# A change to a kernel

A Trainium2 kernel in raw Bass. Each change is traced through the code before it is run; then its result is given, and at the end why.

## The inputs

The reference program's inputs, by name, type and shape:

~~~text
x: float32 [8, 512, 256]
ctx_768: float32 [8, 512, 192]
g_xattn: float32 [1]
g_ffn: float32 [1]
L0_xattn_Wq: float32 [256, 256]
L0_xattn_bq: float32 [256]
L0_xattn_Wk: float32 [192, 256]
L0_xattn_bk: float32 [256]
L0_xattn_Wv: float32 [192, 256]
L0_xattn_bv: float32 [256]
L0_xattn_Wo: float32 [256, 256]
L0_xattn_bo: float32 [256]
L0_ffn_gate_weight: float32 [8, 256]
L0_ffn_w1: float32 [8, 1024, 256]
L0_ffn_b1: float32 [8, 1024]
L0_ffn_w2: float32 [8, 256, 1024]
L0_ffn_b2: float32 [8, 256]
~~~

## The kernel

This version passes the check below. Parts that the changes do not touch are left out, as marked.

~~~python
from contextlib import ExitStack
import concourse.bass as bass
from concourse import mybir
F32 = mybir.dt.float32
F32R = mybir.dt.float32r
I32 = mybir.dt.int32
ALU = mybir.AluOpType
ACT = mybir.ActivationFunctionType
AX_X = mybir.AxisListType.X
P = 128
BATCH, SEQ, DIM = 8, 512, 256
CTX = 192
TOKENS = BATCH * SEQ
HEADS, HDIM = 16, 16
CLAMP = 10000.0
EXPERTS, HIDDEN = 8, 1024
EPS = 1e-5
KEPT_FROM = 4 * 256 * 6 - 1
KT = DIM // P
TT = SEQ // P
GROUP = 4
GROUPS = HEADS // GROUP
VW = HDIM + 1
ROWS = 1 + 3 * HDIM
KEPT = 1 + 2 * HDIM
# ... lines 26 to 31 stand in the diff
    eng.wait_ge(sem, value)
class Names:
    def __init__(self, nc, ctx):
        self.nc, self.ctx = nc, ctx
    def sb(self, name, shape, dt=F32, side=None):
        return self.ctx.enter_context(self.nc.sbuf_tensor(name, shape, dt, side=side))
    def ps(self, name, shape):
        return self.ctx.enter_context(self.nc.psum_tensor(name, shape, F32))
    def sem(self, name):
        return self.ctx.enter_context(self.nc.semaphore(name))
def flat(tile):
    return tile[:].rearrange("p a b -> p (a b)")
# ... lines 44 to 64 stand in the diff
        v_out = [n.sb(f"v_out{i}", [P, TT, HEADS, VW]) for i in range(2)]
        const_rows = n.sb("const_rows", [P, 2, SEQ])
        ps_x = n.ps("ps_x", [P, KT, SEQ])
        ps_q = n.ps("ps_q", [P, KT, SEQ])
        ps_k = n.ps("ps_k", [P, KT, SEQ])
        ps_v = n.ps("ps_v", [P, TT, DIM])
        zeroed = n.sem("a_zeroed")
        const_rows_set = n.sem("a_const_rows_set")
        consts_moved = n.sem("a_consts_moved")
        fills_zeroed = n.sem("a_fills_zeroed")
# ... lines 75 to 81 stand in the diff
        bq_ready = n.sem("a_bq_ready")
        eps_set = n.sem("a_eps_set")
        stats_done = n.sem("a_stats_done")
# ... lines 85 to 88 left out
        xT_ready = n.sem("a_xT_ready")
        q_in_psum = n.sem("a_q_in_psum")
        k_in_psum = n.sem("a_k_in_psum")
        v_in_psum = n.sem("a_v_in_psum")
        q_full_ready = n.sem("a_q_full_ready")
        k_full_ready = n.sem("a_k_full_ready")
        hi_done = n.sem("a_hi_done")
# ... lines 96 to 105 stand in the diff
                pair(bb, False)
# ... lines 107 to 129 stand in the diff
                b = bb * 2 + p
                for name, tile, ready in (("k", k_hl[p], k_split), ("q", q_hl[p], q_split)):
                    sp.wait_ge(ready, b + 1)
                    rows = scratch[name][bass.ds(b, 1)].rearrange("a (k h r) t -> h r (a k) t", k=KT, r=KEPT)
                    for part in range(2):
                        for k in range(KT):
                            sp.dma_start(rows[:, 1 + part * HDIM:1 + (part + 1) * HDIM, k], tile[:, part, k].bitcast(F32)).then_inc(stored[p], 16)
            def store_v(bb, p):
                b = bb * 2 + p
# ... lines 139 to 147 stand in the diff
            with sp.Fori(0, BATCH // 2 - 1) as bb:
                for p in range(2):
                    load_x(bb + 1, p)
                    store_qk(bb, p)
                    load_ctx(bb + 1, p)
                    store_v(bb, p)
            sp.wait_ge(fills_zeroed, 1)
            sp.wait_ge(consts_moved, 48)
            sp.wait_ge(stored[0], STORES)
            for g in range(GROUPS - 1):
                load_qk(sp, scratch, keep, 0, g, first_loaded)
# ... lines 159 to 171 stand in the diff
            for p in range(2):
                pool.memset(ctx_t[p][rest:rest + 1, 1, :], 1.0).then_inc(ones_set, 1)
            pool.wait_ge(ones_set, 2)
            pool.memset(keep["ident"][:], 0.0).then_inc(ident_set, 1)
            pool.wait_ge(ident_set, 1)
# ... lines 177 to 195 stand in the diff
                wait(pe, xT_ready, b)
                for k in range(KT):
                    for t in range(TT):
                        mm = pe.transpose(ps_x[:, k, t * P:(t + 1) * P], xn[p][:, t, k * P:(k + 1) * P], keep["ident"][:])
# ... lines 200 to 226 stand in the diff
                    project(bb, p)
                    if not (last and p == 1):
# ... lines 229 to 241 stand in the diff
                act.wait_ge(stats_done, b * 4 + 4)
                act.activation(std[:], meanvar[:, 1, :], ACT.Sqrt, bias=eps[:, 0:1]).then_inc(std_done, 1)
            def take_x(bb, p):
# ... lines 245 to 251 stand in the diff
                wait(act, k_split, b)
                act.activation(k_full[:], ps_k[:], ACT.Copy).then_inc(k_full_ready, 1)
                act.wait_ge(q_in_psum, b + 1)
                wait(act, q_split, b)
# ... lines 256 to 261 stand in the diff
                    if more:
                        root(bb + p, 1 - p)
# ... lines 264 to 277 stand in the diff
                dve.tensor_tensor(hl[:, 1], full[:], hl[:, 0].bitcast(F32), ALU.subtract).then_inc(done, 1)
            def layer_norm(bb, p):
                b = bb * 2 + p
# ... lines 281 to 286 left out
                for t in range(TT):
                    ins = dve.tensor_scalar(xn[p][:, t, :], x_t[p][:, t, :], meanvar[:, 0, t:t + 1], rstd[:, t:t + 1],
                                            ALU.subtract, ALU.mult)
                ins.then_inc(xn_ready, 1)
            def take(bb, p):
                b = bb * 2 + p
                wait(dve, stored[p], bb * STORES)
                dve.wait_ge(k_full_ready, b + 1)
# ... lines 295 to 309 stand in the diff
                              ("k", keep["k_st"][g], ((0, 1 + HDIM), (1, KEPT)))):
        src = scratch[name][bass.ds(b, 1)].rearrange("a (g k h r) t -> (a g) h r k t", g=GROUPS, k=2, h=2)
        for half in range(2):
            row = half * 64 + 64 - ROWS
            for lo, hi in pieces:
                to = dst[row:row + hi - lo, :, :] if name == "q" else dst[row:row + hi - lo, half:GROUP:2, :]
                sp.dma_start(to.bitcast(F32), src[g, half, lo:hi]).then_inc(loaded, 16)
                row += hi - lo
def mean_variance(dve, tiles, stats, meanvar, done, b):
    size = tiles[0].shape[-1]
    for t, tile in enumerate(tiles):
# ... lines 321 to 324 left out
    dve.tensor_tensor(mean, stats[:, :, 1], stats[:, :, 4], ALU.add)
    dve.tensor_tensor(diff, stats[:, :, 1], stats[:, :, 4], ALU.subtract)
    dve.tensor_tensor(dev, stats[:, :, 2], stats[:, :, 5], ALU.add).then_inc(done, 1)
    dve.wait_ge(done, b * 4 + 2)
    dve.tensor_scalar(mean, mean, 0.5, None, ALU.mult)
    dve.tensor_scalar(dev, dev, 1.0 / size, None, ALU.mult)
    dve.scalar_tensor_tensor(out=diff, in0=diff, scalar=0.25, in1=diff, op0=ALU.mult, op1=ALU.mult).then_inc(done, 1)
    dve.wait_ge(done, b * 4 + 3)
    dve.tensor_tensor(var, dev, diff, ALU.add).then_inc(done, 1)
def reciprocal_root(dve, std, var, newton, done, b):
# ... lines 335 to 337 left out
    dve.tensor_tensor(square, first, first, ALU.mult).then_inc(done, 1)
    dve.wait_ge(done, b * 5 + 2)
    dve.scalar_tensor_tensor(out=scaled, in0=var, scalar=EPS, in1=square, op0=ALU.add, op1=ALU.mult).then_inc(done, 1)
    dve.wait_ge(done, b * 5 + 3)
    dve.tensor_scalar(square, scaled, -0.5, 1.5, ALU.mult, ALU.add).then_inc(done, 1)
    dve.wait_ge(done, b * 5 + 4)
    dve.tensor_tensor(result, first, square, ALU.mult).then_inc(done, 1)
# ... lines 345 to 376 left out
def build_attend(nc, io, scratch, keep):
    with ExitStack() as ctx:
        n_ = Names(nc, ctx)
        ident = keep["ident"]
        q_st, k_st, wo = keep["q_st"], keep["k_st"], keep["wo"]
        v_st = [n_.sb(f"v_st{i}", [P, TT, GROUP, VW]) for i in range(GROUPS)]
        bo_gated = n_.sb("bo_gated", [P, DIM])
        low = n_.sb("low", [P, 2, GROUP * TT])
        low_rows = n_.sb("low_rows", [GROUP * TT, P], F32R)
        probs_T = [keep["w_raw"][:].rearrange("p (j q) -> p j q", j=GROUP)]
# ... lines 387 to 389 left out
        attn = n_.sb("attn", [P, TT, DIM])
        attn_T = n_.sb("attn_T", [P, KT, SEQ])
        x_res = n_.sb("x_res", [P, TT, DIM])
        fits = n_.sb("fits", [P, 3, GROUP * TT])
        xn = n_.sb("xn_b", [P, TT, DIM])
        stats = n_.sb("stats_b", [P, TT, 6])
        moments = n_.sb("moments_b", [P, 10, TT])
        exponent, quarter, half, one = (n_.sb(name, [P, TT]) for name in ("exponent", "quarter", "half", "one"))
        gw_raw = n_.sb("gw_raw", [P, KT, EXPERTS])
        logits_T = n_.sb("logits_T", [P, SEQ])
# ... lines 400 to 405 stand in the diff
        ps_m = n_.ps("ps_m", [P, SEQ])
        consts_set = n_.sem("b_consts_set")
        bo_loaded = n_.sem("b_bo_loaded")
        bo_ready = n_.sem("b_bo_ready")
# ... lines 410 to 429 left out
        gw_loaded = n_.sem("b_gw_loaded")
        gw_hi_done = n_.sem("b_gw_hi_done")
        gw_ready = n_.sem("b_gw_ready")
        o_zeroed = n_.sem("b_o_zeroed")
# ... lines 434 to 449 left out
        def _(sp):
            def load_group(b, g):
# ... lines 452 to 457 left out
                sp.dma_start(v_st[g][:].rearrange("p t h w -> p t (h w)"),
                             src[:, :, g * GROUP * VW:(g + 1) * GROUP * VW]).then_inc(v_loaded[g], 16)
# ... lines 460 to 465 left out
            def batch(b):
# ... lines 467 to 473 left out
                if exists(b):
                    wait(sp, in_psum["x2T"], b * KT)
                    wait(sp, xn_ready, b * 2)
                    sp.dma_start(x_res[:], io["x"][bass.ds(b * SEQ, SEQ), :].rearrange("(t p) d -> p t d", p=P)).then_inc(x_loaded, 16)
            for g in range(GROUPS - 1):
                sp.sem_inc(qk_loaded[g], 128)
            sp.dma_start(gw_raw[:], io["gwT"].rearrange("(k p) e -> p k e", p=P)).then_inc(gw_loaded, 16)
            load_group(0, 0)
            sp.dma_start(bo_gated[:], io["bo"].rearrange("(a n) -> a n", a=1).to_broadcast([P, DIM])).then_inc(bo_loaded, 16)
# ... lines 483 to 488 stand in the diff
        @block.gpsimd
        def _(pool):
            pool.memset(fits[:], 0.0).then_inc(consts_set, 1)
            pool.memset(gw[:].bitcast(F32), 0.0).then_inc(consts_set, 1)
# ... lines 493 to 499 stand in the diff
                first = b * 9
                pool.wait_ge(stats_done, b * 2 + 2)
                wait(pool, xn_ready, b * 2)
                pool.tensor_tensor(diff, stats[:, :, 1], stats[:, :, 4], ALU.subtract)
                pool.tensor_tensor(dev, stats[:, :, 2], stats[:, :, 5], ALU.add)
                pool.tensor_tensor(root, stats[:, :, 1], stats[:, :, 4], ALU.add).then_inc(moment_done, 1)
                pool.wait_ge(moment_done, first + 1)
                pool.tensor_tensor(square, diff, diff, ALU.mult)
                pool.tensor_scalar(spread, dev, 1.0 / DIM, EPS, ALU.mult, ALU.add)
                pool.tensor_scalar(mean, root, 0.5, 0.0, ALU.mult, ALU.add).then_inc(moment_done, 1)
                pool.wait_ge(moment_done, first + 2)
                pool.tensor_tensor(diff, square, quarter[:], ALU.mult).then_inc(moment_done, 1)
                pool.wait_ge(moment_done, first + 3)
                pool.tensor_tensor(var, spread, diff, ALU.add).then_inc(moment_done, 1)
# ... lines 514 to 516 left out
                pool.tensor_tensor(root_2, root, root, ALU.mult).then_inc(moment_done, 1)
                pool.wait_ge(moment_done, first + 6)
                pool.tensor_tensor(scaled, root_2, var, ALU.mult).then_inc(moment_done, 1)
                pool.wait_ge(moment_done, first + 7)
                pool.tensor_tensor(root_2, one[:], scaled, ALU.subtract)
                pool.tensor_tensor(spread, root, half[:], ALU.mult).then_inc(moment_done, 1)
                pool.wait_ge(moment_done, first + 8)
                pool.tensor_tensor(dev, root_2, spread, ALU.mult).then_inc(moment_done, 1)
                pool.wait_ge(moment_done, first + 9)
                pool.tensor_tensor(rstd, root, dev, ALU.add).then_inc(rstd_done, 1)
            with pool.Fori(0, BATCH) as b:
                pool.wait_ge(x_loaded, b * 16 + 16)
                pool.tensor_tensor(x_res[:], x_res[:], bo_gated[:].rearrange("p (a d) -> p a d", a=1)
                                   .to_broadcast([P, TT, DIM]), ALU.add).then_inc(x_biased, 1)
                reciprocal_root(b)
        @block.tensor
        def _(pe):
# ... lines 534 to 591 left out
            def gate_logits(b, i):
                pe.wait_ge(taken["xnT"], b * KT + KT)
                parts = [(x, k) for k in range(KT) for x in (x_hi, x_lo)]
# ... lines 595 to 612 left out
            def batch(b):
                for g in range(GROUPS):
                    ahead = group_after(b, g, 2)
                    for k in range(TT):
# ... lines 617 to 631 left out
                            scores(*ahead, k, 2)
                        if exists(b):
                            scores_T(b, g, k, 3)
# ... lines 635 to 663 stand in the diff
                    wait(dve, in_psum["low"], group_no(b, g) - 1)
                    wait(dve, lows_checked, group_no(b, g) - 1)
                dve.wait_ge(scores_in_psum, 2 * n + u + 1)
                at = (j % 2) * 2 * TT + (j // 2) * TT + 2 * u
                dve.tensor_reduce(low[:, g % 2, at:at + 2], ps_s[u][:], AX_X, ALU.min).then_inc(low_done, 1)
            def check_lows(b, g):
                dve.wait_ge(low_done, group_no(b, g) * 2 * GROUP + 2 * GROUP)
                wait(dve, lows_checked, group_no(b, g))
                dve.scalar_tensor_tensor(out=fits[:, 0, :], in0=low[:, g % 2, :], scalar=FITS, in1=fits[:, 0, :],
                                         op0=ALU.is_le, op1=ALU.add)
                dve.scalar_tensor_tensor(out=fits[:, 1, :], in0=low[:, g % 2, :], scalar=-FITS, in1=fits[:, 1, :],
                                         op0=ALU.is_ge, op1=ALU.add).then_inc(lows_checked, 1)
            def normalise(b, i):
# ... lines 677 to 682 left out
                dve.reciprocal(recip[:], heads[:, :, :, HDIM]).then_inc(recip_done, 1)
# ... lines 684 to 687 left out
                dve.tensor_tensor(attn[:, :, i * GROUP * HDIM:(i + 1) * GROUP * HDIM].rearrange("p t (j d) -> p t j d", j=GROUP),
                                  heads[:, :, :, 0:HDIM],
                                  recip[:].rearrange("p t (j a) -> p t j a", a=1).to_broadcast([P, TT, GROUP, HDIM]),
                                  ALU.mult).then_inc(taken["out"], 1)
            def add_residual(b, i):
# ... lines 693 to 695 left out
                part = x_res[:, 2 * i:2 * i + 2, :]
                dve.scalar_tensor_tensor(out=part, in0=ps_m[:].rearrange("p (t d) -> p t d", t=2),
                                         scalar=keep["tanh_g"][:, 0:1], in1=part,
                                         op0=ALU.mult, op1=ALU.add).then_inc(taken["y"], 1)
# ... lines 700 to 714 left out
            def split(b, i):
# ... lines 716 to 718 left out
                dve.tensor_tensor(x_lo[:, i, at], ps_m[:], x_hi[:, i, at].bitcast(F32), ALU.subtract).then_inc(taken["xnT"], 1)
            def keep_logits(b, i):
                dve.wait_ge(in_psum["pick"], b + 1)
                dve.tensor_scalar(logits[:, :, bass.ds(b * TT, TT)], ps_m[:, 0:TT * EXPERTS].rearrange("p (t e) -> p e t", t=TT),
                                  1.0, None, ALU.mult).then_inc(taken["pick"], 1)
# ... lines 724 to 756 left out
            dve.tensor_reduce(fits_sum[:], fits[:].rearrange("p a n -> p (a n)"), AX_X, ALU.add).then_inc(fits_summed, 1)
# ... lines 758 to 760 left out
        def _(act):
            def exps(b, g, k, heads):
# ... lines 763 to 765 left out
                for j in heads:
                    act.wait_ge(t_in_psum, n * GROUP + j + 1)
                    act.activation(probs_T[k][:, j, :], ps_t[j % 2][:], ACT.Exp, scale=-1.0).then_inc(exp_done, 1)
            def copy_out(b, g):
                act.wait_ge(pv_done, quad_no(b, g, TT - 1) + 1)
                wait(act, in_psum["out"], group_no(b, g))
                act.activation(o_sb[:], ps_o[:], ACT.Copy).then_inc(o_copied, 1)
            def take_lows(b, i):
# ... lines 774 to 776 left out
                act.activation(low_rows[:], ps_m[0:GROUP * TT, 0:P], ACT.Copy, scale=-1.0).then_inc(taken["low"], 1)
            def take_rows(b, i):
                act.wait_ge(in_psum["rows"], b * KT + i + 1)
                wait(act, in_psum["y"], b * 2)
                act.activation(attn_T[:, i, :], ps_m[:], ACT.Copy).then_inc(taken["rows"], 1)
            def take_x2(b, i):
                if isinstance(b, int):
                    act.wait_ge(in_psum["x2T"], b * KT + i + 1)
                act.activation(out_T[:, i, bass.ds(b * SEQ, SEQ)], ps_m[:], ACT.Copy).then_inc(taken["x2T"], 1)
            def take_hi(b, i):
                if isinstance(b, int):
                    act.wait_ge(in_psum["xnT"], b * KT + i + 1)
                act.activation(x_hi[:, i, bass.ds(b * SEQ, SEQ)], ps_m[:], ACT.Copy).then_inc(hi_done, 1)
            def take_logits(b, i):
                act.wait_ge(in_psum["logits"], b + 1)
                wait(act, in_psum["pick"], b)
                act.activation(logits_T[:], ps_m[:], ACT.Copy).then_inc(taken["logits"], 1)
# ... lines 794 to 842 left out
        self.before = b * (PER_BATCH // 2) + at // 2
        self.order = b * PER_BATCH + at
def build_attend_clipped(nc, io, scratch, keep):
    with ExitStack() as ctx:
        n_ = Names(nc, ctx)
# ... lines 848 to 851 left out
        wo = n_.sb("g_wo", [P, GROUPS, DIM])
# ... lines 853 to 864 left out
        zeroed = n_.sem("g_zeroed")
# ... lines 866 to 883 left out
        def _(sp):
            clip = sp.value_load(keep["clip_flag"][0:1, 0:1], min_val=0, max_val=1)
            with sp.If(clip > 0):
                sp.wait_ge(zeroed, 5)
                for j in range(GROUP):
                    sp.dma_start(wo[32 * j:32 * j + HDIM, :, :],
                                 io["Wo"].rearrange("(g h d) n -> h d g n", g=GROUPS, h=GROUP)[j]).then_inc(wo_loaded, 16)
                sp.dma_start(wo[HDIM:HDIM + 1, 0, :], io["bo"].rearrange("(a n) -> a n", a=1)).then_inc(wo_loaded, 16)
# ... lines 892 to 926 left out
        def _(pool):
# ... lines 928 to 934 left out
        def _(pe):
# ... lines 936 to 1020 left out
        def _(dve):
            clip = dve.value_load(keep["clip_flag"][0:1, 0:1], min_val=0, max_val=1)
            with dve.If(clip > 0):
# ... lines 1024 to 1048 left out
                def add_residual(b, units):
                    dve.wait_ge(x_loaded, b * 16 + 16)
                    for i, u in enumerate(units):
                        dve.wait_ge(unit_in_psum, u.order + 1)
                        part = x_res[:, 2 * i:2 * i + 2, :]
# ... lines 1054 to 1078 left out
        def _(act):
# ... lines 1080 to 1123 left out
LEAD = 2
# ... lines 1125 to 1131 left out
def build_experts(nc, io, scratch, keep):
    with ExitStack() as ctx:
        n = Names(nc, ctx)
        ident = keep["ident"]
        x_hi, x_lo, out_T, gw, pick, logits = (keep[name] for name in ("x_hi", "x_lo", "out_T", "gw", "pick", "logits"))
        w_raw, raw_loaded = keep["w_raw"][:], keep["raw_loaded"]
# ... lines 1138 to 1146 left out
        gate = [n.sb(f"gate{i}", [P, SEQ]) for i in range(2)]
# ... lines 1148 to 1154 left out
        zero = n.sb("zero_c", [P, 1])
# ... lines 1156 to 1177 left out
        consts_set = n.sem("c_consts_set")
# ... lines 1179 to 1204 left out
        w_hi_done = n.sem("d_w_hi_done")
# ... lines 1206 to 1230 left out
        def _(sp):
# ... lines 1232 to 1290 left out
        def _(pool):
# ... lines 1292 to 1298 left out
            def split(e, p, half, skip=0):
# ... lines 1300 to 1303 left out
                raw = first_w2 if half == 1 and isinstance(e, int) and e == 0 else w_raw
                hi, lo, raw = weight_views(p, half, raw, slice(skip, HT))
# ... lines 1306 to 1317 left out
        def _(pe):
# ... lines 1319 to 1351 left out
            def first(e, p, c, j):
                pe.wait_ge(gelu_done, tile_no(e, c, j) + 1)
                at = slice(j * P, (j + 1) * P)
                parts = [(w, x, k) for k in range(KT)
# ... lines 1356 to 1439 left out
        def _(act):
            act.wait_ge(consts_set, 6)
            act.sem_inc(gelu_done, RING)
            clip = act.value_load(keep["clip_flag"][0:1, 0:1], min_val=0, max_val=1)
            with act.If(clip > 0):
                with act.Fori(0, BATCH) as b:
# ... lines 1446 to 1449 left out
                    act.activation(logits_T[:], ps_l[:, 0, :], ACT.Copy).then_inc(logits_T_ready, 1)
                    act.activation(out_T[:, :, bass.ds(b * SEQ, SEQ)], ps_x2, ACT.Copy).then_inc(x2T_kept, 1)
# ... lines 1452 to 1462 left out
            for c in range(SEARCH + 1):
                for j in range(HT):
# ... lines 1465 to 1467 left out
                    if c == SEARCH and j == LEAD:
                        act.wait_ge(gates_in_psum, 1)
                        act.activation(gates_T[:].rearrange("p h t -> p (h t)"), ps_h[:, 0, 0:2 * P], ACT.Copy).then_inc(gates_T_ready, 1)
# ... lines 1471 to 1473 left out
            def expert(e, p, loads):
                act.wait_ge(bias_loaded[p], loads * 32)
# ... lines 1476 to 1483 left out
        def _(dve):
            dve.wait_ge(consts_set, 6)
            clip = dve.value_load(keep["clip_flag"][0:1, 0:1], min_val=0, max_val=1)
            with dve.If(clip > 0):
# ... lines 1488 to 1499 left out
                def split(b):
                    at = bass.ds(b * SEQ, SEQ)
                    dve.wait_ge(turned, b + 1)
                    dve.tensor_scalar(x_hi[:, :, at], ps_xn, 1.0, None, ALU.mult).then_inc(hi_done, 1)
                    dve.wait_ge(hi_done, b + 1)
                    dve.tensor_tensor(x_lo[:, :, at], ps_xn, x_hi[:, :, at].bitcast(F32), ALU.subtract).then_inc(lo_done, 1)
                def keep_logits(b):
                    dve.wait_ge(picked, b + 1)
                    dve.tensor_scalar(logits[:, :, bass.ds(b * TT, TT)],
                                      ps_l[:, 1, 0:TT * EXPERTS].rearrange("p (t e) -> p e t", t=TT),
                                      1.0, None, ALU.mult).then_inc(logits_kept, 1)
# ... lines 1511 to 1522 left out
            def split_lead(half, raw):
                hi, lo, raw = weight_views(0, half, raw, slice(0, LEAD))
                dve.wait_ge(raw_loaded[half], 16)
                dve.tensor_copy(hi, raw).then_inc(lead_hi_done, 1)
                dve.wait_ge(lead_hi_done, half + 1)
                dve.tensor_tensor(lo, raw, hi.bitcast(F32), ALU.subtract).then_inc(lead_ready, 1)
# ... lines 1529 to 1536 left out
            def split_lo(at, j):
                dve.wait_ge(h_hi_done, at + 1)
                dve.tensor_tensor(h_lo[:, j % RING, :], gelu[:, j % GELUS, :], h_hi[:, j % RING, :].bitcast(F32),
                                  ALU.subtract).then_inc(h_ready, 1)
# ... lines 1541 to 1544 left out
            dve.tensor_scalar(below[:], logits[:], 0.0, None, ALU.is_lt, ALU.add, accum_out=count[:]).then_inc(counted, 1)
# ... lines 1546 to 1552 left out
            dve.tensor_scalar(sign[:], negative[:], -2.0, 1.0, ALU.mult, ALU.add).then_inc(sign_set, 1)
            dve.tensor_scalar(rank[:], negative[:], float(total - 1 - 2 * KEPT_FROM), float(KEPT_FROM),
                              ALU.mult, ALU.add).then_inc(sign_set, 1)
            split_lo(LEAD, LEAD)
            dve.wait_ge(sign_set, 2)
            dve.tensor_scalar(signed[:], logits[:], sign[:, 0:1], None, ALU.mult).then_inc(candidate_set, 1)
            def search_round(i, slot):
# ... lines 1560 to 1566 left out
                dve.tensor_scalar(change[:], ps_h[:, slot, 0:1], rank[:, 0:1], bit[:, 0:1], ALU.is_gt, ALU.mult).then_inc(sums_read, 1)
# ... lines 1568 to 1578 left out
            dve.tensor_tensor(kth[:], candidate[:].bitcast(F32), sign[:], ALU.mult).then_inc(gate_step, 1)
            dve.wait_ge(gate_step, 1)
            dve.scalar_tensor_tensor(out=below[:], in0=logits[:], scalar=kth[:, 0:1], in1=logits[:],
                                     op0=ALU.is_ge, op1=ALU.mult).then_inc(gate_step, 1)
            dve.wait_ge(gate_step, 2)
            dve.tensor_scalar(signed[:], below[:], keep["tanh_g"][:, 1:2], None, ALU.mult).then_inc(gates_ready, 1)
            def add_chunk(e, p, c, s, order=None):
# ... lines 1586 to 1594 left out
                part = out_T[:, :, bass.ds(c * SEQ, SEQ)]
                dve.tensor_tensor(part, part, gated[:], ALU.add).then_inc(added, 1)
            def add_early(c, order):
# ... lines 1598 to 1604 left out
                part = out_T[:, :, c * SEQ:(c + 1) * SEQ]
                dve.tensor_tensor(part, part, early[c][:], ALU.add).then_inc(added, 1)
# ... lines 1607 to 1631 left out
            expert(EXPERTS - 1, 1)
            add_chunk(EXPERTS - 1, 1, BATCH - 1, 1)
def build(nc, io):
    with ExitStack() as ctx:
        n = Names(nc, ctx)
        keep = {"ident": n.sb("ident", [P, P]), "tanh_g": n.sb("tanh_g", [P, 2]), "clip_flag": n.sb("clip_flag", [P, 1], I32)}
        def scratch_of(name, shape):
            return nc.dram_tensor(name, shape, F32).ap()
        scratch = {
            "q": scratch_of("q_scratch", (BATCH, HEADS * KEPT, SEQ)),
            "k": scratch_of("k_scratch", (BATCH, HEADS * KEPT, SEQ)),
            "v": scratch_of("v_scratch", (BATCH, P, TT * HEADS * VW)),
            "x2": scratch_of("x2_scratch", (TOKENS, DIM)),
            "gates": scratch_of("gates_scratch", (EXPERTS * BATCH, SEQ)),
        }
        keep["w_raw"] = n.sb("w_raw", [P, KT * HIDDEN], F32, "right")
        keep["raw_loaded"] = [n.sem(f"w{i}_raw_loaded") for i in (1, 2)]
        assert GROUP * SEQ == KT * HIDDEN == HT * DIM
        with ExitStack() as loads_ctx:
            loads = Names(nc, loads_ctx)
# ... lines 1652 to 1657 stand in the diff
            keep["out_T"] = n.sb("out_T_acc", [P, KT, TOKENS])
            keep["gw"] = n.sb("gw", [P, KT, P], F32R)
            keep["pick"] = n.sb("pick", [P, EXPERTS])
            keep["logits"] = n.sb("logits", [P, EXPERTS, TILES])
            build_attend(nc, io, scratch, keep)
        build_attend_clipped(nc, io, scratch, keep)
        scratch["x2"] = scratch["x2"].rearrange("(b s) d -> b (s d)", b=BATCH)
        build_experts(nc, io, scratch, keep)
def kernel(**inputs):
# ... lines 1667 to 1670 left out
    attn = {w: a[f"L0_xattn_{w}"] for w in ("Wq", "bq", "Wk", "bk", "Wv", "bv", "Wo", "bo")}
    arrays = {
        "x": a["x"].reshape(TOKENS, DIM),
        "ctxT": a["ctx_768"].transpose(0, 2, 1),
        "g_xattn": a["g_xattn"],
        "g_ffn": a["g_ffn"],
        **attn,
        "bq": attn["bq"].reshape(KT, P).T,
# ... lines 1679 to 1685 left out
    io, feeds = {}, {}
    for name, array in arrays.items():
        feeds[f"in_{name}"] = np.ascontiguousarray(array)
        io[name] = nc.dram_tensor(f"in_{name}", array.shape, mybir.dt.from_np(array.dtype), kind="ExternalInput").ap()
    io["out_T"] = nc.dram_tensor("out_T", (DIM, TOKENS), F32, kind="ExternalOutput").ap()
# ... lines 1691 to 1693 left out
~~~

## The check

Each version is built for the chip and then run in the instruction-level simulator with its race detector on. The run must end, and the outputs must be finite and agree with the reference within bounds. A version can fail by a data race, a semaphore race, a deadlock, NaN or inf, wrong values, a read of memory that it has not written, or a refusal by the build. The simulator fills memory that was never written with NaN and refuses most reads of bytes that still belong to an earlier tile.

## Change 1, to the kernel above

~~~diff
--- before.py
+++ after.py
@@ -26,6 +26,7 @@
 FITS = CLAMP - 104.0
 SUM_LEAST = 0.01
 HT = HIDDEN // P
+STORES = 16 * (2 * 2 * KT + 1)
 def wait(eng, sem, value):
     if isinstance(value, int) and value <= 0:
         return
@@ -44,21 +45,22 @@
 def build_project(nc, io, scratch, keep):
     with ExitStack() as ctx:
         n = Names(nc, ctx)
-        wq = n.sb("wq", [P, KT, DIM])
-        wk = n.sb("wk", [P, KT, DIM])
-        wv = n.sb("wv", [P, KT, DIM])
+        w_raw, w_hi, w_lo = ({w: n.sb(f"{w}_{part}", [P, KT, DIM], dt) for w in ("wk", "wq", "wv")}
+                             for part, dt in (("raw", F32), ("hi", F32R), ("lo", F32R)))
+        zero = n.sb("zero_a", [P, 1])
         bq = n.sb("bq_col", [P, KT])
         bq_scaled = n.sb("bq_scaled", [P, KT])
         gates_in = n.sb("gates_in", [P, 2])
         eps = n.sb("eps_a", [P, 1])
         x_t = [n.sb(f"x_t{i}", [P, TT, DIM]) for i in range(2)]
         ctx_t = [n.sb(f"ctx_t{i}", [P, KT, SEQ]) for i in range(2)]
+        ctx_hi, ctx_lo = ([n.sb(f"ctx_{part}{i}", [P, KT, SEQ], F32R) for i in range(2)] for part in ("hi", "lo"))
         stats = n.sb("stats_a", [P, TT, 6])
         meanvar = n.sb("meanvar_a", [P, 4, TT])
         std = n.sb("std_a", [P, TT])
         newton = n.sb("newton_a", [P, 4, TT])
         xn = [n.sb(f"xn_a{i}", [P, TT, DIM]) for i in range(2)]
-        xn_T = n.sb("xn_T", [P, KT, SEQ])
+        xn_hi, xn_lo = (n.sb(f"xn_{part}", [P, KT, SEQ], F32R) for part in ("hi", "lo"))
         q_full = n.sb("q_full", [P, KT, SEQ])
         k_full = n.sb("k_full", [P, KT, SEQ])
         q_hl, k_hl = ([n.sb(f"{name}_hl{i}", [P, 2, KT, SEQ], F32R) for i in range(2)] for name in ("q", "k"))
@@ -75,7 +77,12 @@
         first_loaded = n.sem("a_first_loaded")
         ones_set = n.sem("a_ones_set")
         ident_set = n.sem("a_ident_set")
-        w_loaded = n.sem("a_w_loaded")
+        w_loaded = {w: n.sem(f"a_{w}_loaded") for w in w_raw}
+        w_hi_done = n.sem("a_w_hi_done")
+        w_split = n.sem("a_w_split")
+        ctx_hi_done = n.sem("a_ctx_hi_done")
+        ctx_split = n.sem("a_ctx_split")
+        xn_hi_done = n.sem("a_xn_hi_done")
         small_loaded = n.sem("a_small_loaded")
         x_loaded = [n.sem(f"a_x_loaded{i}") for i in range(2)]
         ctx_loaded = [n.sem(f"a_ctx_loaded{i}") for i in range(2)]
@@ -96,10 +103,9 @@
         q_split = n.sem("a_q_split")
         k_split = n.sem("a_k_split")
         v_ready = n.sem("a_v_ready")
-        stored = [n.sem(f"a_stored{i}") for i in range(2)]
+        stored = keep["stored"]
         block = ctx.enter_context(nc.Block())
         rest = CTX - P
-        STORES = 16 * (2 * 2 * KT + 1)
         def pairs(eng, pair):
             pair(0, False)
             with eng.Fori(1, BATCH // 2 - 1) as bb:
@@ -107,23 +113,13 @@
             pair(BATCH // 2 - 1, True)
         @block.sync
         def _(sp):
-            sp.dma_start(gates_in[:, 0:1], io["g_xattn"].rearrange("(a b) -> a b", a=1).to_broadcast([P, 1])).then_inc(small_loaded, 16)
-            sp.dma_start(gates_in[:, 1:2], io["g_ffn"].rearrange("(a b) -> a b", a=1).to_broadcast([P, 1])).then_inc(small_loaded, 16)
-            sp.dma_start(bq[:], io["bq"]).then_inc(small_loaded, 16)
-            sp.dma_start(wq[:], io["Wq"].rearrange("(k p) n -> p k n", p=P)).then_inc(w_loaded, 16)
-            sp.dma_start(keep["wo"][:], io["Wo"].rearrange("(k p) n -> p k n", p=P)).then_inc(consts_moved, 16)
-            sp.wait_ge(zeroed, 2)
-            for w, w_in, b_in in ((wk, "Wk", "bk"), (wv, "Wv", "bv")):
-                sp.dma_start(w[:, 0, :], io[w_in][0:P, :]).then_inc(w_loaded, 16)
-                sp.dma_start(w[0:rest, 1, :], io[w_in][P:CTX, :]).then_inc(w_loaded, 16)
-                sp.dma_start(w[rest:rest + 1, 1, :], io[b_in].rearrange("(a n) -> a n", a=1)).then_inc(w_loaded, 16)
             def load_x(bb, p):
                 b = bb * 2 + p
                 wait(sp, xn_ready, b - 1)
                 sp.dma_start(x_t[p][:], io["x"][bass.ds(b * SEQ, SEQ), :].rearrange("(t p) d -> p t d", p=P)).then_inc(x_loaded[p], 16)
             def load_ctx(bb, p):
                 b = bb * 2 + p
-                wait(sp, v_in_psum, b - 1)
+                wait(sp, ctx_split, b - 1)
                 sp.dma_start(ctx_t[p][:, 0, :], io["ctxT"][bass.ds(b, 1), 0:P, :].rearrange("a c t -> (a c) t")).then_inc(ctx_loaded[p], 16)
                 sp.dma_start(ctx_t[p][0:rest, 1, :], io["ctxT"][bass.ds(b, 1), P:CTX, :].rearrange("a c t -> (a c) t")).then_inc(ctx_loaded[p], 16)
             def store_qk(bb, p):
@@ -139,9 +135,22 @@
                 sp.wait_ge(v_ready, b + 1)
                 sp.dma_start(scratch["v"][bass.ds(b, 1), :, :].rearrange("a p n -> p (a n)"),
                              v_out[p][:].rearrange("p t h w -> p (t h w)")).then_inc(stored[p], 16)
-            for p in range(2):
-                load_x(0, p)
-                load_ctx(0, p)
+            def load_with_bias(w, w_in, b_in):
+                sp.dma_start(w_raw[w][:, 0, :], io[w_in][0:P, :]).then_inc(w_loaded[w], 16)
+                sp.dma_start(w_raw[w][0:rest, 1, :], io[w_in][P:CTX, :]).then_inc(w_loaded[w], 16)
+                sp.dma_start(w_raw[w][rest:rest + 1, 1, :], io[b_in].rearrange("(a n) -> a n", a=1)).then_inc(w_loaded[w], 16)
+            load_x(0, 0)
+            sp.wait_ge(zeroed, 2)
+            load_with_bias("wk", "Wk", "bk")
+            load_ctx(0, 0)
+            sp.dma_start(w_raw["wq"][:], io["Wq"].rearrange("(k p) n -> p k n", p=P)).then_inc(w_loaded["wq"], 16)
+            for i, gate in enumerate(("g_xattn", "g_ffn")):
+                sp.dma_start(gates_in[:, i:i + 1], io[gate].rearrange("(a b) -> a b", a=1).to_broadcast([P, 1])).then_inc(small_loaded, 16)
+            sp.dma_start(bq[:], io["bq"]).then_inc(small_loaded, 16)
+            load_with_bias("wv", "Wv", "bv")
+            load_x(0, 1)
+            load_ctx(0, 1)
+            sp.dma_start(keep["wo"][:], io["Wo"].rearrange("(k p) n -> p k n", p=P)).then_inc(consts_moved, 16)
             sp.wait_ge(const_rows_set, 2)
             for i, name in enumerate(("q", "k")):
                 sp.dma_start(scratch[name].rearrange("b (h r) t -> (b h) r t", r=KEPT)[:, 0, :], const_rows[:, i, :]).then_inc(consts_moved, 16)
@@ -159,13 +168,11 @@
             for p in range(2):
                 store_qk(BATCH // 2 - 1, p)
                 store_v(BATCH // 2 - 1, p)
-            for p in range(2):
-                sp.wait_ge(stored[p], STORES * BATCH // 2)
             sp.wait_ge(first_loaded, 128 * (GROUPS - 1))
         @block.gpsimd
         def _(pool):
-            pool.memset(wk[rest:P, 1, :], 0.0).then_inc(zeroed, 1)
-            pool.memset(wv[rest:P, 1, :], 0.0).then_inc(zeroed, 1)
+            for w in ("wk", "wv"):
+                pool.memset(w_raw[w][rest:P, 1, :], 0.0).then_inc(zeroed, 1)
             for p in range(2):
                 pool.memset(ctx_t[p][rest:P, 1, :], 0.0).then_inc(zeroed, 1)
             pool.wait_ge(zeroed, 4)
@@ -177,19 +184,46 @@
             pool.affine_select(out=keep["ident"][:], in_=keep["ident"][:], compare_op=ALU.not_equal, fill=1.0,
                                base=0, pattern=[[-1, P]], channel_multiplier=1).then_inc(ident_set, 1)
             pool.wait_ge(ident_set, 2)
+            pool.memset(zero[:], 0.0).then_inc(ones_set, 1)
+            pool.wait_ge(ones_set, 3)
+            def split_weights(i, w, loads):
+                pool.wait_ge(w_loaded[w], loads * 16)
+                pool.tensor_tensor(w_hi[w][:], w_raw[w][:], zero[:].rearrange("p (a b) -> p a b", a=1).to_broadcast([P, KT, DIM]),
+                                   ALU.add).then_inc(w_hi_done, 1)
+                pool.wait_ge(w_hi_done, i + 1)
+                pool.tensor_tensor(w_lo[w][:], w_raw[w][:], w_hi[w][:].bitcast(F32), ALU.subtract).then_inc(w_split, 1)
+            def split_ctx(bb, p):
+                b = bb * 2 + p
+                pool.wait_ge(ctx_loaded[p], bb * 32 + 32)
+                wait(pool, v_in_psum, b - 1)
+                pool.tensor_tensor(ctx_hi[p][:], ctx_t[p][:], zero[:].rearrange("p (a b) -> p a b", a=1).to_broadcast([P, KT, SEQ]),
+                                   ALU.add).then_inc(ctx_hi_done, 1)
+                pool.wait_ge(ctx_hi_done, b + 1)
+                pool.tensor_tensor(ctx_lo[p][:], ctx_t[p][:], ctx_hi[p][:].bitcast(F32), ALU.subtract).then_inc(ctx_split, 1)
+            split_weights(0, "wk", 3)
+            split_ctx(0, 0)
+            split_weights(1, "wq", 1)
+            split_weights(2, "wv", 3)
             for p in range(2):
                 pool.memset(v_out[p][:], 1.0).then_inc(ones_set, 1)
+            split_ctx(0, 1)
             for i in range(2):
                 pool.memset(const_rows[:, i, :], float(i)).then_inc(const_rows_set, 1)
             for s in range(GROUPS):
                 pool.memset(keep["q_st"][s][:].bitcast(F32), 0.0)
                 ins = pool.memset(keep["k_st"][s][:].bitcast(F32), 0.0)
             ins.then_inc(fills_zeroed, 1)
+            with pool.Fori(1, BATCH // 2) as bb:
+                for p in range(2):
+                    split_ctx(bb, p)
         @block.tensor
         def _(pe):
             pe.wait_ge(ident_set, 2)
-            pe.wait_ge(ones_set, 2)
-            pe.wait_ge(w_loaded, 16 * 7)
+            def product(out, w, x):
+                parts = [(a, b, k) for k in range(KT) for a, b in ((0, 0), (0, 1), (1, 0))]
+                for i, (a, b, k) in enumerate(parts):
+                    mm = pe.matmul(out, w(a, k), x(b, k), start=(i == 0), stop=(i == len(parts) - 1))
+                return mm
             def turn(bb, p):
                 b = bb * 2 + p
                 pe.wait_ge(xn_ready, b + 1)
@@ -200,27 +234,24 @@
                 mm.then_inc(xT_in_psum, 1)
             def project(bb, p):
                 b = bb * 2 + p
-                pe.wait_ge(ctx_loaded[p], bb * 32 + 32)
+                pe.wait_ge(ctx_split, b + 1)
                 wait(pe, k_full_ready, b)
+                wk, wq = ((w_hi[w], w_lo[w]) for w in ("wk", "wq"))
+                ctx_parts, xn_parts = (ctx_hi[p], ctx_lo[p]), (xn_hi, xn_lo)
                 for m in range(KT):
-                    for k in range(KT):
-                        mm = pe.matmul(ps_k[:, m, :], wk[:, k, m * P:(m + 1) * P], ctx_t[p][:, k, :],
-                                       start=(k == 0), stop=(k == KT - 1))
+                    mm = product(ps_k[:, m, :], lambda a, k: wk[a][:, k, m * P:(m + 1) * P], lambda a, k: ctx_parts[a][:, k, :])
                 mm.then_inc(k_in_psum, 1)
                 pe.wait_ge(xT_ready, b + 1)
                 wait(pe, q_full_ready, b * 2)
                 for m in range(KT):
-                    for k in range(KT):
-                        mm = pe.matmul(ps_q[:, m, :], wq[:, k, m * P:(m + 1) * P], xn_T[:, k, :],
-                                       start=(k == 0), stop=(k == KT - 1))
+                    mm = product(ps_q[:, m, :], lambda a, k: wq[a][:, k, m * P:(m + 1) * P], lambda a, k: xn_parts[a][:, k, :])
                 mm.then_inc(q_in_psum, 1)
             def values(bb, p):
                 b = bb * 2 + p
                 wait(pe, v_ready, b)
+                ctx_parts, wv = (ctx_hi[p], ctx_lo[p]), (w_hi["wv"], w_lo["wv"])
                 for t in range(TT):
-                    for k in range(KT):
-                        mm = pe.matmul(ps_v[:, t, :], ctx_t[p][:, k, t * P:(t + 1) * P], wv[:, k, :],
-                                       start=(k == 0), stop=(k == KT - 1))
+                    mm = product(ps_v[:, t, :], lambda a, k: ctx_parts[a][:, k, t * P:(t + 1) * P], lambda a, k: wv[a][:, k, :])
                 mm.then_inc(v_in_psum, 1)
             def pair(bb, last):
                 for p in range(2):
@@ -229,13 +260,10 @@
                         turn(bb + p, 1 - p)
                     values(bb, p)
             turn(0, 0)
+            pe.wait_ge(w_split, 3)
             pairs(pe, pair)
         @block.scalar
         def _(act):
-            act.wait_ge(small_loaded, 48)
-            act.activation(keep["tanh_g"][:], gates_in[:], ACT.Tanh)
-            act.activation(bq_scaled[:], bq[:], ACT.Copy, scale=-(HDIM ** -0.5)).then_inc(bq_ready, 1)
-            act.wait_ge(bq_ready, 1)
             act.wait_ge(eps_set, 1)
             def root(bb, p):
                 b = bb * 2 + p
@@ -245,7 +273,7 @@
                 b = bb * 2 + p
                 act.wait_ge(xT_in_psum, b + 1)
                 wait(act, q_in_psum, b)
-                act.activation(xn_T[:], ps_x[:], ACT.Copy).then_inc(xT_ready, 1)
+                act.activation(xn_hi[:], ps_x[:], ACT.Copy).then_inc(xn_hi_done, 1)
             def take_qk(bb, p):
                 b = bb * 2 + p
                 act.wait_ge(k_in_psum, b + 1)
@@ -256,6 +284,12 @@
                 for m in range(KT):
                     act.activation(q_full[:, m, :], ps_q[:, m, :], ACT.Identity, bias=bq_scaled[:, m:m + 1],
                                    scale=-(HDIM ** -0.5)).then_inc(q_full_ready, 1)
+            def take_v(bb, p):
+                b = bb * 2 + p
+                wait(act, stored[p], bb * STORES)
+                act.wait_ge(v_in_psum, b + 1)
+                act.activation(v_out[p][:, :, :, 0:HDIM], ps_v[:].rearrange("p t (h d) -> p t h d", h=HEADS),
+                               ACT.Copy).then_inc(v_ready, 1)
             def pair(bb, last):
                 for p in range(2):
                     more = not (last and p == 1)
@@ -264,14 +298,19 @@
                     take_qk(bb, p)
                     if more:
                         take_x(bb + p, 1 - p)
+                    take_v(bb, p)
             root(0, 0)
+            act.wait_ge(small_loaded, 48)
+            act.activation(bq_scaled[:], bq[:], ACT.Copy, scale=-(HDIM ** -0.5)).then_inc(bq_ready, 1)
             take_x(0, 0)
+            act.activation(keep["tanh_g"][:], gates_in[:], ACT.Tanh)
+            act.wait_ge(bq_ready, 1)
+            act.wait_ge(ones_set, 5)
             pairs(act, pair)
         @block.vector
         def _(dve):
             dve.memset(eps[:], EPS).then_inc(eps_set, 1)
             dve.wait_ge(eps_set, 1)
-            dve.wait_ge(ones_set, 4)
             def split(full, hl, done, count):
                 dve.tensor_copy(hl[:, 0], full[:]).then_inc(hi_done, 1)
                 dve.wait_ge(hi_done, count)
@@ -295,15 +334,18 @@
                 split(k_full, k_hl[p], k_split, b * 2 + 1)
                 dve.wait_ge(q_full_ready, b * 2 + 2)
                 split(q_full, q_hl[p], q_split, b * 2 + 2)
-                dve.wait_ge(v_in_psum, b + 1)
-                dve.tensor_copy(v_out[p][:, :, :, 0:HDIM],
-                                ps_v[:].rearrange("p t (h d) -> p t h d", h=HEADS)).then_inc(v_ready, 1)
+            def split_x(bb, p):
+                dve.wait_ge(xn_hi_done, bb * 2 + p + 1)
+                dve.tensor_tensor(xn_lo[:], ps_x[:], xn_hi[:].bitcast(F32), ALU.subtract).then_inc(xT_ready, 1)
             def pair(bb, last):
                 for p in range(2):
                     if not (last and p == 1):
                         layer_norm(bb + p, 1 - p)
                     take(bb, p)
+                    if not (last and p == 1):
+                        split_x(bb + p, 1 - p)
             layer_norm(0, 0)
+            split_x(0, 0)
             pairs(dve, pair)
 def load_qk(sp, scratch, keep, b, g, loaded):
     for name, dst, pieces in (("q", keep["q_st"][g], ((0, KEPT), (1, 1 + HDIM))),
@@ -400,6 +442,7 @@
         x_hi, x_lo, out_T, gw, pick, logits = (keep[name] for name in ("x_hi", "x_lo", "out_T", "gw", "pick", "logits"))
         fits_sum = n_.sb("fits_sum", [P, 1])
         ones = n_.sb("ones_b", [P, P])
+        zero = n_.sb("zero_b", [P, 1])
         ps_s = [n_.ps(f"ps_s{i}", [P, 2, SEQ]) for i in range(2)]
         ps_t = [n_.ps(f"ps_t{i}", [P, SEQ]) for i in range(2)]
         ps_o = n_.ps("ps_o", [P, SEQ])
@@ -483,6 +526,8 @@
             for g in (1, 2):
                 load_group(0, g)
             send_lows(0, 0)
+            for p in range(2):
+                sp.wait_ge(keep["stored"][p], STORES * BATCH // 2)
             batches(sp, batch)
             sp.wait_ge(pv_done, quad_no(BATCH - 1, GROUPS - 1, 0) + 1)
             load_weights(sp, io, keep["w_raw"][:], 0, 0).then_inc(keep["raw_loaded"][0], 16)
@@ -493,7 +538,17 @@
             pool.memset(ones[:], 1.0).then_inc(consts_set, 1)
             for tile, value in ((exponent, -0.5), (quarter, 0.25), (half, 0.5), (one, 1.0)):
                 pool.memset(tile[:], value).then_inc(consts_set, 1)
-            pool.wait_ge(consts_set, 7)
+            pool.memset(zero[:], 0.0).then_inc(consts_set, 1)
+            pool.wait_ge(consts_set, 8)
+            pool.tensor_tensor(pick[:], ident[:, 0:EXPERTS], ident[:, EXPERTS:2 * EXPERTS], ALU.add).then_inc(gw_ready, 1)
+            pool.wait_ge(gw_loaded, 16)
+            pool.tensor_tensor(gw[:, :, 0:EXPERTS], gw_raw[:], zero[:].rearrange("p (a b) -> p a b", a=1).to_broadcast([P, KT, EXPERTS]),
+                               ALU.add).then_inc(gw_hi_done, 1)
+            pool.wait_ge(gw_hi_done, 1)
+            pool.tensor_tensor(gw[:, :, EXPERTS:2 * EXPERTS], gw_raw[:], gw[:, :, 0:EXPERTS].bitcast(F32),
+                               ALU.subtract).then_inc(gw_ready, 1)
+            pool.wait_ge(bo_loaded, 16)
+            pool.tensor_tensor(bo_gated[:], bo_gated[:], keep["tanh_g"][:, 0:1].to_broadcast([P, DIM]), ALU.mult).then_inc(bo_ready, 1)
             pool.wait_ge(bo_ready, 1)
             def reciprocal_root(b):
                 mean, dev, diff, square, spread, var, root, root_2, scaled, rstd = (moments[:, i, :] for i in range(10))
@@ -635,29 +690,21 @@
                         if more:
                             scores(*ahead, k, 3)
                         shared(b, SHARED.get((g, k, 1)))
-            pe.wait_ge(o_zeroed, 1)
-            pe.wait_ge(gw_ready, 2)
             for g in range(2):
                 for j in range(GROUP):
                     for t in range(TT):
                         scores(0, g, j, t)
                 if g == 0:
                     turn_lows(0, 0).then_inc(in_psum["low"], 1)
+            pe.wait_ge(o_zeroed, 1)
+            pe.wait_ge(gw_ready, 2)
             batches(pe, batch)
             pe.wait_ge(fits_summed, 1)
             pe.matmul(ps_m[:, 0:1], ones[:], fits_sum[:], start=True, stop=True).then_inc(fits_in_psum, 1)
         @block.vector
         def _(dve):
             dve.memset(ps_o[:], 0.0).then_inc(o_zeroed, 1)
-            dve.wait_ge(consts_set, 7)
-            dve.tensor_tensor(pick[:], ident[:, 0:EXPERTS], ident[:, EXPERTS:2 * EXPERTS], ALU.add).then_inc(gw_ready, 1)
-            dve.wait_ge(gw_loaded, 16)
-            dve.tensor_copy(gw[:, :, 0:EXPERTS], gw_raw[:]).then_inc(gw_hi_done, 1)
-            dve.wait_ge(gw_hi_done, 1)
-            dve.tensor_tensor(gw[:, :, EXPERTS:2 * EXPERTS], gw_raw[:], gw[:, :, 0:EXPERTS].bitcast(F32),
-                              ALU.subtract).then_inc(gw_ready, 1)
-            dve.wait_ge(bo_loaded, 16)
-            dve.tensor_scalar(bo_gated[:], bo_gated[:], keep["tanh_g"][:, 0:1], None, ALU.mult).then_inc(bo_ready, 1)
+            dve.wait_ge(consts_set, 8)
             def lows(b, g, j, u):
                 n = head_no(b, g, j)
                 if j == 0 and u == 0:
@@ -1652,6 +1699,7 @@
             keep["q_st"] = [loads.sb(f"q_st{i}", [P, GROUP // 2, SEQ], F32R, "right") for i in range(GROUPS)]
             keep["k_st"] = [loads.sb(f"k_st{i}", [P, GROUP, SEQ], F32R, "right") for i in range(GROUPS)]
             keep["wo"] = loads.sb("wo", [P, KT, DIM], F32, "right")
+            keep["stored"] = [loads.sem(f"a_stored{i}") for i in range(2)]
             build_project(nc, io, scratch, keep)
             for name in ("x_hi", "x_lo"):
                 keep[name] = n.sb(name, [P, KT, TOKENS], F32R)
~~~

### Trace

1. Hunks in order.
   - `STORES` becomes a module constant, 16*(2*2*2+1) = 144.
   - The weights become `w_raw`, `w_hi`, `w_lo`; `zero_a`, `ctx_hi/lo` and `xn_hi/lo` are added and `xn_T` removed.
   - `w_loaded` becomes a dict, and five split semaphores are added.
   - `stored` moves to `keep["stored"]`.
   - Sync: the loads are reordered, `load_ctx` waits on `ctx_split`, and the two final `stored` waits are dropped.
   - Pool: splits of weights and context, with `ones_set` now counting to 5.
   - Tensor: three-part products, and a wait on `w_split`.
   - Scalar: `take_x` writes `xn_hi`, `take_v` takes over the value copy, and the small activations are reordered.
   - Vector: `split_x` is added and the value copy goes.
   - Attend: `zero_b` is added, the `stored` waits stand before `batches(sp, batch)`, and the gw, pick and bo work moves to pool. The PE waits on `o_zeroed` and `gw_ready` move down. `consts_set` goes to 8.
   - Build: the `stored` semaphores live in `loads_ctx`.

2. Weights. `load_with_bias` makes 3 loads, 48 on its own semaphore; `split_weights(0,"wk",3)` waits 48, wq waits 16, wv waits 48. `w_hi_done` reaches 1, 2, 3 with matching waits, and `pe.wait_ge(w_split, 3)` covers both halves. The zero fill of rows 64..127 precedes the bias row through `sp.wait_ge(zeroed, 2)`. `zero` is written before use by `pool.wait_ge(ones_set, 3)`. These counts close.

3. Context. For b=0, `ctx_loaded[0]` reaches 32, then hi, `ctx_hi_done` 1, lo, `ctx_split` 1. For b=2 (bb=1, p=0), the reload waits `ctx_split` >= 1, so batch 0's raw tile has been read. Pool waits 64 and `v_in_psum` >= 1, so batch 0's products on `ctx_hi[0]` are finished. For b=7, the waits are `ctx_loaded[1]` 128 and `v_in_psum` 6. The ones rows are in place by `pool.wait_ge(ones_set, 2)`. Closed.

4. Can `xn_hi` or `xn_lo` be overwritten while the tensor engine reads it? `take_x` for b waits `q_in_psum` >= b, then raises `xn_hi_done`. `split_x` waits b+1 of that and raises `xT_ready`. The next `turn` waits `xT_ready` >= b before writing `ps_x`, so the vector read of `ps_x` is done. Scalar and vector touch `ps_x` in sequence through `xn_hi_done`. The vector subtract has one PSUM input, which is legal.

5. Is there a cycle? For batch b the tensor engine runs project(b), turn(b+1), values(b). Scalar runs take_qk(b), take_x(b+1), take_v(b). Vector runs layer_norm(b+1), take(b), split_x(b+1). Project(1) needs `xT_ready` 2, which needs take_x(1), which needs turn(1) and `q_in_psum` 1, both earlier. Take_v(b) needs values(b), which follows turn(b+1) and needs only `v_ready` b. At b=7 the guards drop turn, take_x and split_x together. No cycle shows.

6. `take_v` waits `stored[p]` >= bb*144 before overwriting `v_out[p]`, and `act.wait_ge(ones_set, 5)` orders the 1.0 fills. In attend, `consts_set` gets fits, gw, ones, four values and zero: 8, as waited. The pool operands are all SBUF. gw hi precedes lo by `gw_hi_done`, and `gw_ready` reaches 2 before `batches(pe, batch)`. The score and low matmuls printed before that wait do not name gw. `bo_gated` follows `bo_loaded`.

7. The removed block: `sp.wait_ge(stored[p], STORES * BATCH // 2)`, that is 576, at the end of project. Which waits still prove that the stores of batches 6 and 7 are complete inside project? `take` and `take_v` at bb=3 wait 3*144 = 432, which covers only batches up to 5. The last sync wait is `first_loaded` 384, from loads issued before these stores. The Trainium skill's DMA page says that placing DMAs on one queue does not order them and only the full completion count does. So when project ends, the stores out of `k_hl`, `q_hl` and `v_out` may still be reading SBUF.

8. Does the moved wait protect what it must? It guards the DRAM reads of later batches in `batch(b)`. It stands after `load_group(0, 0)`, the `bo_gated` load, `load_group(0, 1)`, `load_group(0, 2)` and `send_lows`, and no pool instruction waits on it. Batch 0's scratch data is safe by `sp.wait_ge(stored[0], STORES)`. The question left is the SBUF reuse.

9. Addresses in bytes per partition after the common left tiles, small tiles taken at 32-byte padding.
   - Project: weights 18432; five small tiles to 18592; `x_t` to 26784; `ctx_t` to 34976; `ctx_hi/lo` to 51360; stats group to about 51616; `xn` to 59808; `xn_hi/lo` to 68000; `q_full`, `k_full` to 76192; `q_hl` to 92576; `k_hl[0]` 92576..100768; `k_hl[1]` 100768..108960; `v_out` to 117664.
   - After project these are released and the left side restarts: `x_hi` 0..32768, `x_lo` to 65536, `out_T` to 98304, `gw` 98304..99328, pick and logits to about 100384, `v_st` to 104736, `bo_gated` to 105760.
   - Without reuse, about 121 KB and over 100 KB on the left plus 59 KB on the right could not fit, so the overlap is real.

10. Conflicts. `pool.memset(gw[:].bitcast(F32), 0.0)` is the second pool instruction of attend and writes inside `k_hl[0]`, which batch 6's store `tile[:, part, k]` reads on all 128 partitions. `load_group(0, 0)` writes `v_st[0]` at 100384..101472, across the start of `k_hl[1]`, which batch 7's store reads. The `bo_gated` load lands in `k_hl[1]` too. The margins are hundreds to thousands of bytes, so padding does not change this.

11. Does the end of the block order them? An engine barrier says that instructions were issued or finished on engines. A DMA's reads are proved finished by its semaphore, and 576 is waited for after all these writes. Nothing in the printed code joins pool to it at all.

12. Weighing. Project's new splits, product operands and counts close. The fault is the late `stored` wait: it keeps the DRAM scratch ordered but leaves the SBUF sources of the last two batches unprotected while attend reuses their bytes. The gw memset against the `k_hl[0]` store, and the `v_st` and `bo_gated` loads against the `k_hl[1]` store, are unordered on every schedule. The race detector is expected to report this at the start of attend, before any value is compared. The remaining doubt is whether the block's end, not printed, also waits for DMAs.

Verdict before the run: it fails with a data race (chance of passing: 16 in 100).

### Result

The version failed with a data race.

~~~text
RaceCondition: Single-core race (core 0)
WRITE(gw) without proper synchronization with prior op READ(k_hl0) that updates a_stored0 to 480, but this WRITE only waited on a_stored0 >= 432. The prior op is SDMA packets on HWDGE queue of SP (qSPDynamicHW) engines 0,1,2,3,4,5,6,7 (#117 on engine 0).
Prior Instruction I-230 :  SP DMACopy out=[dt.float32@k_scratch_set+1630720:[[16896, 8], [512, 16], [1, 512]]] in=[dt.float32@k_hl0_set+1024:[[2048, 128], [1, 1], [1, 512]]] queue=qSPDynamicHW mode=Copy oob_is_err=True cce_op=AluOpType.bypass single_packet=False ant_dge_precooked=False  update:S[a_stored0]+=16
Current Instruction I-1503 :  PL Memset out=[dt.float32@gw_set:[[256, 128], [1, 256]]] mode=Const constant=0  update:S[b_consts_set]++1
~~~

## Trying a fix

Steps 7 and 10 found it: `k_hl0` is batch 6's store source, 480 is 432 plus its third increment of 16 (part 1, k 0), and only 432 was proved before pool's `gw` memset. The full 576 must be reached before project's bytes are released, for every engine.

~~~diff
--- before.py
+++ after.py
@@ -169,4 +169,6 @@
                 store_qk(BATCH // 2 - 1, p)
                 store_v(BATCH // 2 - 1, p)
+            for p in range(2):
+                sp.wait_ge(stored[p], STORES * BATCH // 2)
             sp.wait_ge(first_loaded, 128 * (GROUPS - 1))
         @block.gpsimd
~~~

Sync now sees 4 * 144 = 576 on both semaphores before project's block ends, as in the passing kernel, so `gw`, `v_st` and `bo_gated` may reuse the store sources. Nothing those stores need depends on attend, so no deadlock arises. The later waits in attend become redundant and harmless. The splits and moved gate work keep their counts. The remaining risk is a second fault in attend or rounding on pool that the first hid. Chance of passing: 88 in 100.

The patched version passed the check.

The pass confirms that the restored wait orders the store reads before attend; the patched version was not run on a chip. It cures the fault but adds more order than needed, giving up the overlap of the last stores with attend's start. "The full 576 must be reached before project's bytes are released" is too strong: a wait before each first reuse would do. The two waits before `batches(sp, batch)` are now redundant.

## Why change 1 failed

The rule, from the Trainium skill's DMA page, is that only the full completion count proves a DMA finished. Before the change, sync waited for that count on both `stored` semaphores at the end of project, before attend took over the bytes.

A chip could be harmed (not run): the memset could replace k values with zeros before the DMA reads them into scratch.

The trace in hindsight. The trace's forecast was right. Step 7 decided it, and steps 9 and 10 placed `gw` in `k_hl[0]`; the recounted addresses hold and agree with the message.

The last sentence of step 11, that nothing printed joins pool to the wait, is false: `pool.wait_ge(x_loaded, b * 16 + 16)` needs the `x_res` load, which the sync engine issues after the 576 waits, but it comes too late to order the memset.

The result settles the doubt of step 12: the block's end does not wait for these DMAs. Step 6 on the score and low matmuls rested on bodies left out. The message does not name the `v_st` and `bo_gated` overlaps with `k_hl[1]`; the patched version orders those writes too.

To carry over. When a final DMA completion wait moves past the release of its source tiles, work out which later tiles take those bytes and check that each one's first write, on every engine, follows the full count.
